# A change to a kernel

A Trainium2 kernel in Tile for eight cores. Each change is traced through the code before it is run; then its result is given, and at the end why.

## The inputs

From the reference program:

~~~python
kernel_name = 'mk_macaron_d1_jaxref_r4_24a286'
~~~

The reference program's inputs, by name, type and shape, before any split over the cores:

~~~text
L0_attn_x: bfloat16 [2, 2048, 256]
L0_attn_Wq: bfloat16 [256, 256]
L0_attn_bq: bfloat16 [256]
L0_attn_Wk: bfloat16 [256, 256]
L0_attn_bk: bfloat16 [256]
L0_attn_Wv: bfloat16 [256, 256]
L0_attn_bv: bfloat16 [256]
L0_attn_Wo: bfloat16 [256, 256]
L0_attn_bo: bfloat16 [256]
L0_ffn_gate_w: bfloat16 [16, 256]
L0_ffn_Wg: bfloat16 [16, 512, 256]
L0_ffn_Wu: bfloat16 [16, 512, 256]
L0_ffn_Wd: bfloat16 [16, 256, 512]
L0_ffn_Ws_g: bfloat16 [512, 256]
L0_ffn_Ws_u: bfloat16 [512, 256]
L0_ffn_Ws_d: bfloat16 [256, 512]
~~~

## The kernel

This version passes the check below. Parts that the changes do not touch are left out, as marked.

~~~python
import numpy as np
import ml_dtypes
import concourse.bass as bass
from concourse import mybir
from concourse.libnrt import (
    PhysicalAddress,
    get_dma_mask_from_physical,
    logical_to_physical_core_id,
)
from concourse.kernels.custom_comms.operand import DstId, remote_transfer
BF = mybir.dt.bfloat16
F32 = mybir.dt.float32
I32 = mybir.dt.int32
U32 = mybir.dt.uint32
U16 = mybir.dt.uint16
I16 = mybir.dt.int16
F16 = mybir.dt.float16
A = mybir.AluOpType
ACTF = mybir.ActivationFunctionType
AX = mybir.AxisListType
PSUM = bass.MemoryType.PSUM
P = 128
NT = 16
D = 256
FF = 512
T = 16
STEPS = (2048, 128, 8, 1, 16)
EPS = 1e-5
G4 = ("core_b", "hbm")
SAFE = 64.0
def input_shard_spec():
    return {
        "L0_attn_x": ("core_a", None, None),
        "L0_attn_Wq": (G4, None),
        "L0_attn_Wk": (G4, None),
        "L0_attn_Wv": (G4, None),
        "L0_attn_bq": (G4,),
        "L0_attn_bk": (G4,),
        "L0_ffn_Wg": (G4, None, None),
        "L0_ffn_Wu": (G4, None, None),
        "L0_ffn_Wd": (G4, None, None),
    }
def _consts():
# ... lines 44 to 50 left out
    f["iota16"] = np.tile(np.arange(16, dtype=np.float32), (P, 1))
# ... lines 52 to 56 left out
    f["onesb"] = ob
    f["ident"] = np.eye(P, dtype=np.float32)
    sel = np.zeros((P, P), np.float32)
    for m in range(P):
# ... lines 61 to 97 left out
    tok = np.tile(np.arange(16)[None, :] * P + p[:, None], (1, 4))
    row, exp = np.arange(P) // 4, np.arange(P) % 4
    same = (exp[:, None] == exp[None, 0:64]).astype(np.float32)
    above = same * (row[:, None] == row[None, 0:64] + 1)
# ... lines 102 to 104 left out
def _pack(d, np_dt):
    off, cols, c = {}, [], 0
    for k, v in d.items():
        off[k] = (c, v.shape[1])
        cols.append(v)
        c += v.shape[1]
    return off, np.concatenate(cols, 1).astype(np_dt), c
NODE = 128
NOSYNC = mybir.DependencyInfo(mybir.DependencyClass.NoSync, mybir.DependencyReason.SCHED_ONLY)
SYNC = mybir.DependencyInfo(mybir.DependencyClass.Sync, mybir.DependencyReason.DATA)
def _phys(lg, node_id):
    return logical_to_physical_core_id(lg, node_id, trn_type="TRN2")
def exchange(tc, sends, outs, expect, after=(), to=None):
    nc = tc.nc
    with tc.collective(
        replica_groups=[list(range(8))], shared_outs=outs, sems=len(outs), alternate_barrier_sems=True
    ) as cc:
        same = [_phys(l, 0) for l in range(NODE)] == [_phys(l, 1) for l in range(NODE)]
        for arm in tc.SwitchCoreId([mybir.EngineType.Pool], n=NODE if same else 4 * NODE):
            nid = arm.node_id_4 & 1
            ps = arm.pa.phys
            lg = next(l for l in range(NODE) if _phys(l, nid) == ps)
            me = lg % 8
            for i, piece in enumerate(sends(me)):
                taken = 0
                trs = []
                for dst_rank, dst, src, n in piece:
                    pd = _phys(lg - me + dst_rank, nid)
                    free = get_dma_mask_from_physical(ps, pd) & ~taken
                    mine = [e for e in range(16) if free >> e & 1][:n]
                    assert len(mine) == n, (ps, pd, bin(free))
                    m = sum(1 << e for e in mine)
                    taken |= m
                    pa = PhysicalAddress.from_phys(pd)
                    trs.append(
                        remote_transfer(
                            dst_ids=[DstId(rid=pa.rid, pnc=pa.pnc)],
                            dma_engine_mask=m,
                            remote_sem=cc.sems[i].sem,
                            src=src,
                            dst=dst,
                        )
                    )
                if trs:
                    sent = cc.remote_dma_fused(trs)
                    for d in after:
                        tc.add_manual_dep(sent.ins, d.name, SYNC, reason="sends what these accumulate")
                else:
                    cc.wait_entry_barrier(synchronizes=[])
            if to is not None and me == to:
                for i, o in enumerate(outs):
                    cc.wait_inc(cc.sems[i], expect, acquire=[o])
        if to is None:
            for i, o in enumerate(outs):
                cc.wait_inc(cc.sems[i], expect, acquire=[o])
def kernel(tc, ins, outs):
    nc = tc.nc
    V, S, G, PE, SP = nc.vector, nc.scalar, nc.gpsimd, nc.tensor, nc.sync
# ... lines 163 to 179 left out
    with es:
        cst = es.enter_context(tc.tile_pool(name="cst", bufs=1))
        pers = es.enter_context(tc.tile_pool(name="pers", bufs=1))
        x_sb = pers.tile([P, NT, D], BF, name="x_sb", tag="rec")
        xv = x.rearrange("(j p) d -> p j d", p=P)
        idb = cst.tile([P, P], BF, name="idb")
        SP.dma_start(out=idb[:], in_=idram[:])
        g_sb = cst.tile([16, D], BF, name="g_sb")
        S.dma_start(out=g_sb[:], in_=ins["L0_ffn_gate_w"][:])
        SP.dma_start(out=x_sb[:, 0:4], in_=xv[:, 0:4])
        S.dma_start(out=x_sb[:, 4:8], in_=xv[:, 4:8])
        SP.dma_start(out=x_sb[:, 8:12], in_=xv[:, 8:12])
        xload = S.dma_start(out=x_sb[:, 12:16], in_=xv[:, 12:16]).ins
        cb = cst.tile([P, bn], BF, name="cb")
        cf = cst.tile([P, fn], F32, name="cf")
        x_own = pers.tile([P, 4, D], BF, name="x_own")
        SP.dma_start(
            out=x_own[:],
            in_=x[bass.ds(own * 512, 512), :].rearrange("(a p) d -> p a d", p=P),
        )
        ch = cst.tile([P, hn], F16, name="ch")
        def F(k):
            o, n = foff[k]
            return cf[:, o : o + n]
        def B(k):
            o, n = boff[k]
            return cb[:, o : o + n]
        def H(k):
            o, n = hoff[k]
            return ch[:, o : o + n]
        ident = idb[:]
        iox = cst.tile([P, 2, 16, 32], I16, name="iox")
        thr16 = cst.tile([P, len(STEPS), T, 4], I16, name="thr16")
        mhalf = cst.tile([P, 4], F32, name="mhalf")
        G.memset(mhalf[:], -0.5)
        ones = cst.tile([P, P], BF, name="ones")
        V.memset(ones[:], 1.0)
        zero512 = cst.tile([P, 512], BF, name="zero512")
        V.memset(zero512[:], 0.0)
        rank_read = cst.tile([P, 1], BF, name="rank_read")
        V.tensor_copy(out=rank_read[:], in_=ones[:, bass.ds(own_v, 1)])
        wT = es.enter_context(tc.tile_pool(name="wT", bufs=1))
        sm = es.enter_context(tc.tile_pool(name="sm", bufs=2))
        work = es.enter_context(tc.tile_pool(name="work", bufs=2))
        wes = contextlib.ExitStack()
        wst = wes.enter_context(tc.tile_pool(name="wst", bufs=2))
        for o_, i_ in ((cf, fdram), (ch, hdram), (cb, bdram)):
            SP.dma_start(out=o_[:], in_=i_[:])
        def load(eng, out, in_):
            d = eng.dma_start(out=out, in_=in_)
            tc.add_manual_dep(d.ins, xload.name, SYNC, reason="the token rows come first")
        wgT = wT.tile([P, 4, 2, FF], BF, name="wgT")
        wuT = wT.tile([P, 4, 2, FF], BF, name="wuT")
        wdT = wT.tile([P, 4, 4, D], BF, name="wdT")
        wsgT = wT.tile([P, 2, FF], BF, name="wsgT")
        wsuT = wT.tile([P, 2, FF], BF, name="wsuT")
        wsdT = wT.tile([P, 4, D], BF, name="wsdT")
        def load_t(out, in_):
            d = SP.dma_start_transpose(out=out, in_=in_)
            tc.add_manual_dep(d.ins, xload.name, SYNC, reason="the token rows come first")
# ... lines 240 to 246 left out
        tab = [nc.dram_tensor(f"tab{i}", [2048, 264], U16) for i in range(2)]
        accd = [nc.dram_tensor(f"accd{i}", [2048, D], BF) for i in range(2)]
        zero = cst.tile([P, D], BF, name="zero")
        G.memset(zero[:], 0.0)
        wqkT = wT.tile([P, 2, 2, P], BF, name="wqkT")
        wvT = wT.tile([P, 2, 64], BF, name="wvT")
        woT = wT.tile([P, 4, D + 32], BF, name="woT")
        bqk_pad = wT.tile([P, 2], F32, name="bqk_pad")
        btot = wT.tile([1, D], BF, name="btot")
        gT = wT.tile([P, 2, 16], BF, name="gT")
        gTf = wT.tile([P, 2, 16], F32, name="gTf")
        gs = wT.tile([P, 16], F32, name="gs")
        def chain(after, inst):
            if after is not None:
                tc.add_manual_dep(inst.ins, after.name, NOSYNC, reason="the engine takes the work in this order")
            return inst.ins
        def ln_stats(src, n):
            st = sm.tile([P, n, 6], F32, name=f"st{n}")
            mv = sm.tile([P, n, 2], F32, name=f"mv{n}")
            sd = sm.tile([P, n], F32, name=f"sd{n}")
            r = sm.tile([P, n], F32, name=f"rstd{n}")
            q = 4 if n == NT else 2
            for j in range(n):
                V.bn_stats(out=st[:, j], in_=src[:, j])
                stats_done = V.bn_aggr(out=mv[:, j], in_=st[:, j]).ins
                if j % q == q - 1:
                    c = slice(j + 1 - q, j + 1)
                    i_ = G.tensor_scalar(out=sd[:, c], in0=mv[:, c, 1], scalar1=EPS, scalar2=None, op0=A.add)
                    if j >= q:
                        tc.add_manual_dep(i_.ins, powed.name, NOSYNC, reason="one after the other")
                    powed = G.tensor_tensor(out=r[:, c], in0=sd[:, c], in1=mhalf[:, 0:q], op=A.pow).ins
            return mv, r, stats_done, powed
        def neg_mean(mv, r, n, after):
            nm = sm.tile([P, n], F32, name=f"nm{n}")
            chain(after, V.scalar_tensor_tensor(out=nm[:], in0=mv[:, :, 0], scalar=-1.0, in1=r[:], op0=A.mult, op1=A.mult))
            return nm
        def warm(ps, n, after, **kw):
            t = ps.tile([P, 3, 512] if kw["tag"] == "S" else [P, 1, 512], F32, name="warm", **kw)[:, 0]
            for _ in range(n):
                after = chain(after, PE.matmul(t, ones[:], zero512[:], start=True, stop=True, skip_group_check=True))
            return after
        def transpose_w2(ps, src, dst, eng, after=None):
            t = ps.tile([P, 2, FF], BF, tag="tr", bufs=2, name="trt")
            for kd in range(2):
                for f in range(4):
                    after = chain(after, PE.transpose(t[:, kd, f * P : f * P + P], src[:, f, kd * P : kd * P + P], ident))
            eng(dst, t[:])
            return after
        def transpose_wd(ps, src, dst, eng, after=None):
            t = ps.tile([P, 4, D], BF, tag="tr", bufs=2, name="trt")
            for f in range(4):
                for kd in range(2):
                    after = chain(after, PE.transpose(t[:, f, kd * P : kd * P + P], src[:, kd, f * P : f * P + P], ident))
            eng(dst, t[:])
            return after
        def softmax16(lg, raw, mean, g_sum, rs, n):
            bc = lambda t: t.unsqueeze(2).to_broadcast([P, n, 16])
            V.tensor_tensor(out=lg, in0=bc(mean), in1=g_sum.unsqueeze(1).to_broadcast([P, n, 16]), op=A.mult)
            V.tensor_tensor(out=lg, in0=raw, in1=lg, op=A.subtract)
            mx = sm.tile([P, n], F32, name=f"mx{n}")
# ... lines 307 to 310 left out
            sm_ = sm.tile([P, n], F32, name=f"sum{n}")
# ... lines 312 to 314 left out
        def topk(ps, sc, between):
            TH = lambda step: thr16[:, STEPS.index(step)]
            small = lambda name, dt=I16: sm.tile([P, NT, 4], dt, name=name)
            nbc = lambda n: n.unsqueeze(1).to_broadcast([P, NT, 4])
            key = small("key")
            V.tensor_scalar(out=key[:], in0=sc, scalar1=32768.0, scalar2=32767.0, op0=A.mult, op1=A.min)
            mm = None
            def count(k, hi, hstep, lo, lstep, TL, mm):
                ch = work.tile([P, NT, T, 4], BF, name="ch")
                cl = work.tile([P, NT, TL, 4], BF, name=f"cl{TL}")
                at_ = ps.tile([64, TL, 4], F32, tag="e", bufs=2, name="at_")
                v = None
                for j0, j1 in ((0, 10), (10, NT)):
                    v = chain(v, V.tensor_tensor(
                        out=ch[:, j0:j1], in0=hi[:, j0:j1].unsqueeze(2).to_broadcast([P, j1 - j0, T, 4]),
                        in1=TH(hstep).unsqueeze(1).to_broadcast([P, j1 - j0, T, 4]), op=A.is_ge,
# ... lines 331 to 333 left out
                for j0, j1 in ((0, 10), (10, NT)):
                    v = chain(v, V.tensor_tensor(
                        out=cl[:, j0:j1], in0=lo[:, j0:j1].unsqueeze(2).to_broadcast([P, j1 - j0, TL, 4]),
                        in1=TH(lstep)[:, 0:TL].unsqueeze(1).to_broadcast([P, j1 - j0, TL, 4]), op=A.is_ge,
                    ))
                    for j in range(j0, j1):
                        mm = chain(mm, PE.matmul(
                            at_[:].rearrange("p t e -> p (t e)"), ch[:, j].rearrange("p t e -> p (t e)"),
                            cl[:, j].rearrange("p t e -> p (t e)"), start=(j == 0), stop=(j == NT - 1),
                        ))
                ats = sm.tile([64, TL, 4], F16, name=f"ats{TL}")
# ... lines 345 to 347 left out
                cnt = ps.tile([64, TL, 4], F32, tag="e", bufs=2, name="cnt")
                mm = chain(mm, PE.matmul(cnt[:], H("here")[0:64], ats[:], start=True, stop=False))
                mm = chain(mm, PE.matmul(
                    cnt[:], H("above")[0:64], ats[:, 0:1].to_broadcast([64, TL, 4]), start=False, stop=True
                ))
                ind = sm.tile([64, TL, 4], F16, name=f"ind{TL}")
                tot = sm.tile([64, 1], F16, name="tot")
# ... lines 355 to 358 left out
                n = ps.tile([P, 4], F32, tag="e", bufs=2, name="n")
                mm = chain(mm, PE.matmul(n[:], tot[:].to_broadcast([64, P]), H("exp")[0:64], start=True, stop=True))
                return n[:], between(k, mm, v)
            nib = small("nib")
            V.tensor_scalar(out=nib[:], in0=key[:], scalar1=15 * 128, scalar2=None, op0=A.bitwise_and)
# ... lines 364 to 370 left out
            def low(step, src, dst):
                def f(v):
                    return dst, chain(v, V.tensor_scalar(out=dst[:], in0=src[:], scalar1=step, scalar2=None, op0=A.bitwise_and))
                return f
            fine1 = small("fine1", F32)
# ... lines 376 to 382 left out
            M = sm.tile([P, 4, 2, NT], BF, name="M")
# ... lines 384 to 388 left out
            run = sm.tile([P, P], BF, name="run")
            V.tensor_tensor_scan(out=run[:], data0=F("half"), data1=mf, initial=0.0, op0=A.mult, op1=A.add)
            cs = ps.tile([P, P], F32, tag="e", bufs=2, name="cs")
            PE.matmul(cs[:], B("trim1"), mf, start=True, stop=False)
            mm = PE.matmul(cs[:], ones[:], run[:], start=False, stop=True).ins
            rank = sm.tile([P, 4, 2, NT], F32, name="rank")
            V.tensor_tensor(out=rank[:].rearrange("p e c j -> p (e c j)"), in0=cs[:], in1=mf, op=A.mult)
            pos = sm.tile([P, 4, NT], I16, name="pos")
            V.scalar_tensor_tensor(out=pos[:], in0=rank[:, :, 0], scalar=-1.0, in1=rank[:, :, 1], op0=A.add, op1=A.add)
            return pos, mm
        def route(ps, pos, e0):
            pf = pos[:, e0 : e0 + 2].rearrange("p e j -> p (e j)")
            dig = sm.tile([P, 2, 32], I16, name="dig")
            for i, m in enumerate((-16, 15)):
                V.tensor_scalar(out=dig[:, i], in0=pf, scalar1=m, scalar2=None, op0=A.bitwise_and)
            hot = work.tile([P, 2, 16, 32], F16, name="hot", bufs=2)
# ... lines 405 to 408 left out
            Bl = work.tile([P, 16, 32], F16, name="Bl", bufs=2)
# ... lines 410 to 412 left out
            t16 = ps.tile([16, 2, 16], F32, tag="e", bufs=2, name="t16")
# ... lines 414 to 417 left out
            t16s = sm.tile([16, 32], F16, name="t16s")
            V.tensor_copy(out=t16s[:], in_=t16[:].rearrange("p a b -> p (a b)"))
            sp = ps.tile([P, 2, 32], F32, tag="e", bufs=2, name="sp")
            for k in range(2):
                spread = PE.matmul(sp[:, k], H("spread")[0:16, k * P : k * P + P], t16s[:], start=True, stop=True)
            pr = sm.tile([P, 4, 16], F32, name="pr")
# ... lines 424 to 427 left out
            idx = sm.tile([P, 2, 2], I32, name="idx", bufs=4)
            with nc.allow_low_precision("a sum with one nonzero term"):
                last = V.tensor_reduce(out=idx[:].rearrange("p k e -> p (k e)"), in_=pr[:], axis=AX.X, op=A.add)
            return idx, last.ins, spread.ins
        def ffn(ps, stage, sc, xs, xo, base, done, between=None, idle=None, nwarm=0):
            def glu_half(xT, wg, wu, n, h, f0, after):
                step = 512 // n
                gp = ps.tile([P, step, n], F32, tag="g", bufs=2, name="gp")
                up = ps.tile([P, step, n], F32, tag="u", bufs=2, name="up")
                for w, o in ((wg, gp), (wu, up)):
                    for f in range(step):
                        for kd in range(2):
                            after = chain(after, PE.matmul(
                                o[:, f], w[:, kd, (f0 + f) * P : (f0 + f + 1) * P], xT[:, kd], start=(kd == 0), stop=(kd == 1),
                            ))
                ga = work.tile([P, step, n], BF, name="ga", bufs=3)
# ... lines 444 to 446 left out
            hs = work.tile([P, 4, 512], BF, name="hs", bufs=1)
            half = []
            def shared_piece(i, after):
                f0 = i // 2
                if i % 2 == 0:
                    half[:] = [
                        ps.tile([P, 512], F32, tag="g", bufs=2, name="gp"), ps.tile([P, 512], F32, tag="u", bufs=2, name="up")
                    ]
                for kd in range(2):
                    after = chain(after, PE.matmul(
                        half[i % 2][:], (wsgT, wsuT)[i % 2][:, kd, f0 * P : f0 * P + P], xs[:, kd], start=(kd == 0), stop=(kd == 1),
                    ))
                if i % 2:
                    ga = work.tile([P, 2, 256], BF, name="ga", bufs=3)
# ... lines 461 to 465 left out
            def shared_mult(after):
                while late:
                    f0, gv, up = late.pop()
                    chain(after, V.scalar_tensor_tensor(out=hs[:, f0], in0=gv, scalar=0.5, in1=up[:], op0=A.mult, op1=A.mult))
            if between is None:
                def between(k, after, compared):
                    shared_mult(compared)
                    for i in (2 * k, 2 * k + 1):
                        after = shared_piece(i, after)
                    return warm(ps, 1, after, tag="tr", bufs=2)
            pos, sorted_ = topk(ps, sc, between)
            mm = sorted_
            shared_mult(mm)
            xg = []
            idxs = []
            for e0 in (0, 2):
                idx, routed, PE_last = route(ps, pos, e0)
                idxs += [idx[:, :, 0:1], idx[:, :, 1:2]]
                for e in range(2):
                    for k in range(2):
                        t = work.tile([P, 264], U16, name="xg", bufs=8)
# ... lines 487 to 496 left out
            else:
                mm = warm(ps, 14, PE_last, tag="g", bufs=2)
            def rows(e, mm, dv):
                tp = ps.tile([P, 2, 256], BF, tag="tr", bufs=2, name="tp")
                for kd in range(2):
                    for k in range(2):
                        mm = chain(
                            mm, PE.transpose(tp[:, kd, k * P : k * P + P], xg[2 * e + k][:, kd * P : kd * P + P].bitcast(BF), ident)
                        )
                xgT = work.tile([P, 2, 256], BF, name="xgT")
                return mm, chain(dv, V.tensor_copy(out=xgT[:], in_=tp[:])), xgT
            scat = []
            def down(e, h, mm):
                o = [ps.tile([P, D], F32, tag="e", bufs=2, name="eop") for _ in range(2)]
                for k in range(2):
                    for f in range(4):
                        mm = chain(mm, PE.matmul(o[k][:], h[:, f, k * P : k * P + P], wdT[:, e, f], start=(f == 0), stop=(f == 3)))
                for k in range(2):
                    w = xg[2 * e + k][:, 256:264].bitcast(F32)[:, e : e + 1]
                    eo = work.tile([P, D], BF, name="eo", bufs=4)
# ... lines 517 to 523 left out
                    for o_ in scat[2 * e - 2 : 2 * e] if e else []:
                        tc.add_manual_dep(sd, o_.name, SYNC, reason="accumulates after the previous expert")
# ... lines 526 to 528 left out
            for e in range(4):
                h = work.tile([P, 4, 256], BF, name="he", bufs=2)
# ... lines 531 to 540 left out
                elif e < 3:
                    tc.add_manual_dep(dv2, dv.name, NOSYNC, reason="the next rows are ready sooner")
# ... lines 543 to 545 left out
            acc = pers.tile([P, 4, D], F32, name="acc")
            for a2 in range(2):
                o = ps.tile([P, 2, D], F32, tag="e", bufs=2, name="so")
                for a in range(2):
                    for f in range(4):
                        last = PE.matmul(
                            o[:, a], hs[:, f, (2 * a2 + a) * P : (2 * a2 + a + 1) * P], wsdT[:, f],
                            start=(f == 0), stop=(f == 3),
                        ).ins
                V.tensor_tensor(out=acc[:, 2 * a2 : 2 * a2 + 2], in0=o[:], in1=base[:, 2 * a2 : 2 * a2 + 2], op=A.add)
            last = idle(last) or last
            if nwarm:
                warm(ps, nwarm, last, tag="g", bufs=2)
            rec = pers.tile([P, 2, 4, 2, D], BF, name="rec", tag="rec")
            def sends(me):
                b0 = me - me % 4
                return [
                    [
                        (
                            b0 + w, rec[:, a2, me % 4],
                            accd[stage][512 * w + 256 * a2 : 512 * w + 256 * a2 + 256, :].rearrange("(a p) d -> p a d", p=P), 4,
                        )
                        for w in range(4)
                    ]
                    for a2 in range(2)
                ]
            exchange(tc, sends, [rec[:, 0], rec[:, 1]], 16, scat[-2:])
            for a2 in range(2):
                o = ps.tile([P, 2, D], F32, tag="e", bufs=2, name="rs")
                for s in range(4):
                    PE.matmul(
                        o[:].rearrange("p a d -> p (a d)"), ident,
                        rec[:, a2, s].rearrange("p a d -> p (a d)"),
                        start=(s == 0), stop=(s == 3),
                    )
                done(a2, o[:], acc[:, 2 * a2 : 2 * a2 + 2])
        with tc.tile_pool(name="ps1", bufs=1, space=PSUM) as ps, tc.tile_pool(name="f1", bufs=1) as f1:
            warm(ps, 7, None, tag="g", bufs=2)
            g0 = ps.tile([P, 2, 16], BF, tag="tr", bufs=2, name="g0")
            for kd in range(2):
                PE.transpose(g0[:, kd], g_sb[:, kd * P : kd * P + P], ident[0:16, 0:16])
            S.copy(out=gT[:], in_=g0[:])
            S.copy(out=gTf[:], in_=g0[:])
            g1 = ps.tile([P, 16], F32, tag="e", bufs=2, name="g1")
            for kd in range(2):
                PE.matmul(g1[:], ones[:], gT[:, kd], start=(kd == 0), stop=(kd == 1))
            S.copy(out=gs[:], in_=g1[:])
            raw = ps.tile([P, NT, 16], F32, tag="e", bufs=2, name="raw")
            for q in range(4):
                t = ps.tile([P, 2, 512], BF, tag="tr", bufs=2, name="xt")
                for kd in range(2):
                    for j in range(4):
                        PE.transpose(t[:, kd, j * P : j * P + P], x_sb[:, 4 * q + j, kd * P : kd * P + P], ident)
                xT = work.tile([P, 2, 512], BF, name="xT")
                S.copy(out=xT[:], in_=t[:])
                for j in range(4):
                    for kd in range(2):
                        lastraw = PE.matmul(raw[:, 4 * q + j], xT[:, kd, j * P : j * P + P], gT[:, kd], start=(kd == 0), stop=(kd == 1)).ins
                warm(ps, 1, lastraw, tag="g", bufs=2)
            warm(ps, 24, lastraw, tag="g", bufs=2)
            mv, rs, _, pow16 = ln_stats(x_sb, NT)
            i_ = chain(pow16, G.tensor_copy(out=thr16[:].rearrange("p k t e -> p (k t e)"), in_=F("thr")))
            lg = f1.tile([P, NT, 16], F32, name="lg")
            sc1 = f1.tile([P, NT, 4], F32, name="sc1")
            ssum, scaled = softmax16(lg[:], raw[:], mv[:, :, 0], gs[:], rs[:], NT)
            V.tensor_tensor(
                out=sc1[:], in0=lg[:, :, bass.ds(own_v * 4, 4)], in1=ssum[:].unsqueeze(2).to_broadcast([P, NT, 4]), op=A.mult
            )
            nm = neg_mean(mv, rs, NT, scaled)
            tabs = work.tile([P, NT, 264], U16, name="tabs", tag="st", bufs=1)
            G.tensor_copy(out=tabs[:, :, 256:264].bitcast(F32), in_=sc1[:])
            for j in range(NT):
                o_ = tabs[:, j, 0:256].bitcast(BF)
# ... lines 619 to 626 left out
            wq_sb = wst.tile([64, 3, D], BF, name="wq_sb", bufs=1)
            for i, n in enumerate(("Wq", "Wk", "Wv")):
                SP.dma_start(out=wq_sb[:, i], in_=ins["L0_attn_" + n][:])
            bqk = wst.tile([64, 2], BF, name="bqk", bufs=1)
            SP.dma_start(out=bqk[:, 0:1], in_=ins["L0_attn_bq"][:].unsqueeze(1))
            SP.dma_start(out=bqk[:, 1:2], in_=ins["L0_attn_bk"][:].unsqueeze(1))
            bv_sb = wst.tile([P, 2], BF, name="bv_sb", bufs=1)
            SP.dma_start(out=bv_sb[:], in_=ins["L0_attn_bv"][:].rearrange("(k p) -> p k", p=P))
            bo_sb = wst.tile([1, D], BF, name="bo_sb", bufs=1)
            SP.dma_start(out=bo_sb[:], in_=ins["L0_attn_bo"][:].unsqueeze(0))
            wo_nat = wst.tile([P, 2, D], BF, name="wo_nat", bufs=1)
            SP.dma_start(out=wo_nat[:], in_=ins["L0_attn_Wo"][:].rearrange("(k p) i -> p k i", p=P))
            xno = f1.tile([P, 4, D], U16, name="xno")
            G.tensor_copy(out=xno[:], in_=tabs[:, bass.ds(own_g * 4, 4), 0:256])
            for i, k in enumerate(("iota256", "iota16")):
                chain(tabbed, G.tensor_copy(out=iox[:, i], in_=F(k).unsqueeze(2).to_broadcast([P, 16, 32])))
            xnoT = f1.tile([P, 2, 512], BF, name="xnoT")
            def between(k, after, compared):
                return warm(ps, 5, after, tag="tr", bufs=2)
            def xno_late(after):
                t = ps.tile([P, 2, 512], BF, tag="tr", bufs=2, name="xt")
                for kd in range(2):
                    for a in range(4):
                        after = chain(after, PE.transpose(t[:, kd, a * P : a * P + P], xno[:, a, kd * P : kd * P + P].bitcast(BF), ident))
                S.copy(out=xnoT[:], in_=t[:])
                return xnoT[:], warm(ps, 4, after, tag="tr", bufs=2)
            btb = pers.tile([P, D], F32, name="btb")
            def attention_weights(last):
                for i in range(2):
                    t = ps.tile([P, 2, P], F32, tag="e", bufs=2, name="wqp")
                    for kd in range(2):
                        PE.matmul(t[:, kd], wq_sb[:, i, kd * P : kd * P + P], B("permq")[0:64], start=True, stop=True)
                    S.copy(out=wqkT[:, i], in_=t[:])
                t = ps.tile([P, 2, 64], F32, tag="e", bufs=2, name="wvp")
                for kd in range(2):
                    PE.matmul(t[:, kd], wq_sb[:, 2, kd * P : kd * P + P], ident[0:64, 0:64], start=True, stop=True)
                S.copy(out=wvT[:], in_=t[:])
                t = ps.tile([P, 2], F32, tag="e", bufs=2, name="bqp")
                PE.matmul(t[:], B("permq")[0:64], bqk[:], start=True, stop=True)
                V.tensor_copy(out=bqk_pad[:], in_=t[:])
                wop = wst.tile([P, 2, 16, 32], BF, name="wop", bufs=1)
                V.memset(wop[:], 0.0)
                V.tensor_copy(out=wop[:, :, :, 0:16], in_=wo_nat[:].rearrange("p k (h i) -> p k h i", i=16))
                for s in range(4):
                    t = ps.tile([P, D], BF, tag="tr", bufs=2, name="wot")
                    for k in range(2):
                        PE.transpose(t[:, k * P : k * P + P], wop[:, k, 4 * s : 4 * s + 4].rearrange("p h i -> p (h i)"), ident)
                    S.copy(out=woT[:, s, 0:D], in_=t[:])
                t = ps.tile([P, 4, 16], F32, tag="e", bufs=2, name="wogp")
                for s in range(4):
                    for k in range(2):
                        PE.matmul(
                            t[:, s], wop[:, k, 4 * s : 4 * s + 4].rearrange("p h i -> p (h i)"), gT[:, k], start=(k == 0), stop=(k == 1)
                        )
                V.tensor_copy(out=woT[:, :, D : D + 16], in_=t[:])
                V.tensor_tensor(out=woT[:, :, D + 16 : D + 32], in0=t[:], in1=woT[:, :, D : D + 16], op=A.subtract)
                wnT = wst.tile([P, 2, D], BF, name="wnT", bufs=1)
                t = ps.tile([P, 2, D], BF, tag="tr", bufs=2, name="wnt")
                for ki in range(2):
                    for ko in range(2):
                        PE.transpose(t[:, ki, ko * P : ko * P + P], wo_nat[:, ko, ki * P : ki * P + P], ident)
                S.copy(out=wnT[:], in_=t[:])
                t = ps.tile([1, D], F32, tag="e", bufs=2, name="btp")
                for ki in range(2):
                    PE.matmul(t[:], bv_sb[:, ki : ki + 1], wnT[:, ki], start=(ki == 0), stop=(ki == 1))
                V.tensor_tensor(out=btot[:], in0=t[:], in1=bo_sb[:], op=A.add)
                t = ps.tile([P, D], F32, tag="e", bufs=2, name="btb")
                last = PE.matmul(t[:], ones[0:1, :], btot[:], start=True, stop=True).ins
                S.copy(out=btb[:], in_=t[:])
                return last
            x1e = pers.tile([P, 4, D + 32], F32, name="x1e")
            x1 = x1e[:, :, 0:D]
            G.memset(x1e[:, :, D + 16 : D + 32], 0.0)
            def done1(a2, o, acc):
                V.tensor_tensor(out=x1[:, 2 * a2 : 2 * a2 + 2], in0=o, in1=acc, op=A.add)
            ffn(ps, 0, sc1[:], None, xno_late, x_own, done1, between, attention_weights, 10)
            mv1, rs1, stats1, powed1 = ln_stats(x1, 4)
            xn1 = f1.tile([P, 4, D], BF, name="xn1")
            for a in range(4):
                i_ = V.tensor_scalar(
                    out=xn1[:, a], in0=x1[:, a], scalar1=mv1[:, a, 0:1], scalar2=rs1[:, a : a + 1], op0=A.subtract, op1=A.mult
                )
                chain(stats1, i_)
            xn1T = pers.tile([P, 2, 512], BF, name="xn1T")
            for a2 in range(2):
                t = ps.tile([P, 2, 256], BF, tag="tr", bufs=2, name="xt")
                for a in range(2):
                    for kd in range(2):
                        last = PE.transpose(t[:, kd, a * P : a * P + P], xn1[:, 2 * a2 + a, kd * P : kd * P + P], ident).ins
                copied = S.copy(out=xn1T[:, :, 256 * a2 : 256 * a2 + 256], in_=t[:]).ins
            table = cst.tile([P, 1], F32, name="table")
            chain(copied, S.activation(out=table[:], in_=ones[:, 0:1], func=ACTF.Exp))
            for a in range(4):
                chain(powed1, G.tensor_tensor(out=x1[:, a], in0=x1[:, a], in1=btb[:], op=A.add))
            last = warm(ps, 10, last, tag="g", bufs=2)
            x1T = f1.tile([P, 2, 512], F32, name="x1T")
            for kd in range(2):
                t = ps.tile([P, 512], F32, tag="tr", bufs=2, name="x1t")
                for a in range(4):
                    last = chain(last, PE.transpose(t[:, a * P : a * P + P], x1[:, a, kd * P : kd * P + P], F("ident")))
                S.copy(out=x1T[:, kd], in_=t[:])
            last = warm(ps, 3, last, tag="g", bufs=2)
            t = ps.tile([P, 4, 16], F32, tag="e", bufs=2, name="x1g")
            for a in range(4):
                for kd in range(2):
                    last = chain(last, PE.matmul(t[:, a], x1T[:, kd, a * P : a * P + P], gTf[:, kd], start=(kd == 0), stop=(kd == 1)))
            S.copy(out=x1e[:, :, D : D + 16], in_=t[:])
            warm(ps, 4, last, tag="g", bufs=2)
        wes.close()
        xall = pers.tile([P, 4, 2, 512], BF, name="xall", tag="part")
        exchange(
            tc,
            lambda me: [[
                (me - me % 4 + w, xall[:, me % 4].rearrange("p k t -> p (k t)"), xn1T[:].rearrange("p k t -> p (k t)"), 4)
                for w in range(4)
            ]],
            [xall[:]],
            16,
        )
        recy = pers.tile([P, 4, 512], BF, name="recy")
        with tc.tile_pool(name="at", bufs=1) as at:
            ropet = work.tile([P, 2048], F32, name="ropet", tag="st", bufs=1)
            for h in range(4):
                SP.dma_start(out=ropet[32 * h : 32 * h + 32], in_=rdram[:])
            Qt = at.tile([P, 2048], BF, name="Qt")
            Kt = at.tile([P, 2048], BF, name="Kt")
            Vt = at.tile([P, NT, 4, 32], BF, name="Vt")
            V.memset(Vt[:], 1.0)
            yT = at.tile([P, 4, 512], BF, name="yT")
            def qkv_v(ps, o):
                tv = ps.tile([P, 4, 64], F32, tag="O", bufs=2, name="tv")
                for a in range(4):
                    for kd in range(2):
                        PE.matmul(tv[:, a], xall[:, o, kd, a * P : a * P + P], wvT[:, kd], start=(kd == 0), stop=(kd == 1))
                return V.tensor_copy(out=Vt[:, 4 * o : 4 * o + 4, :, 0:16], in_=tv[:].rearrange("p a (h i) -> p a h i", i=16))
            rotated = {}
            def proj(o, i, t):
                for kd in range(2):
                    PE.matmul(t, wqkT[:, i, kd], xall[:, o, kd], start=(kd == 0), stop=(kd == 1))
                tr = at.tile([P, 512], BF, name="qkr", bufs=3)
                rotated[o, i] = tr
                return V.scalar_tensor_tensor(
                    out=tr[:], in0=t, scalar=bqk_pad[:, i : i + 1], in1=ropet[:, o * 512 : o * 512 + 512], op0=A.add, op1=A.mult,
                )
            def rope(o, i, t, act=False):
                tb = slice(o * 512, o * 512 + 512)
                PE.matmul(t, B("msum"), rotated[o, i][:], start=True, stop=True)
                if i == 1:
                    return V.tensor_scalar(out=Kt[:, tb], in0=t, scalar1=F("onesb"), scalar2=None, op0=A.add)
                if act:
                    return S.copy(out=Qt[:, tb], in_=t)
                return V.tensor_copy(out=Qt[:, tb], in_=t)
            def steps(ps, o):
                spare = lambda: ps.tile([P, 512], F32, tag="O", bufs=2, name="pj1")[:]
                return [
                    lambda: proj(o, 0, spare()), lambda: rope(o, 0, spare()),
                    lambda: proj(o, 1, spare()), lambda: rope(o, 1, spare()), lambda: qkv_v(ps, o),
                ]
            def groups_of(q0, w):
                d = q0 // P
                if w == 512:
                    bk = [[(kt, h, 0, 0, 512)] for kt in range(d + 1) for h in range(4)]
                    bk += [[(d + 1, h, 0, 128, 384), (d + 3, h, 384, 384, 128)] for h in range(4)]
                    bk += [[(d + 2, h, 0, 256, 256)] for h in range(4)]
                else:
                    bk = [[(kt, h, 0, 0, 256), (kt + 1, h, 256, 0, 256)] for kt in range(0, d, 2) for h in range(4)]
                    bk += [[(d, h, 0, 0, 256), (d + 1, h, 256, 128, 128)] for h in range(4)]
                n = len(bk) - 4
                return [bk[i : min(i + 3, n)] for i in range(0, n, 3)] + [bk[n : n + 2], bk[n + 2 :]]
            CHUNKS = ((0, 512), (512, 512), (1024, 512), (1536, 256), (1792, 256))
            def attention(ps, before):
                def emit_s(q0, g):
                    t = ps.tile([P, 3, 512], F32, tag="S", bufs=2, name="St")
                    for n, bank in enumerate(g):
                        for kt, h, off, c0, w in bank:
                            PE.matmul(
                                t[:, n, off : off + w], Kt[32 * h : 32 * h + 32, kt * P : kt * P + P],
# ... lines 804 to 808 left out
                    p = at.tile([P, 3, 512], BF, name="Pt", bufs=6)
# ... lines 810 to 823 left out
                def norm(q0, w, O):
                    if w == 512:
                        oc = at.tile([P, w], F32, name="oc", bufs=1)
                        V.tensor_copy(out=oc[:], in_=O[:])
                        O = oc
                    dn = at.tile([P, w], F32, name=f"dn{w}", bufs=1)
                    V.stream_shuffle(dn[:], O[:, 0:w], [16 + i % 16 for i in range(32)])
                    rd = at.tile([P, w], F32, name=f"rd{w}", bufs=1)
                    for c in range(0, w, 256):
                        V.reciprocal(out=rd[:, c : c + 256], in_=dn[:, c : c + 256])
                    c = q0 % 512
                    V.tensor_tensor(out=yT[:, q0 // 512, c : c + w], in0=O[:, 0:w], in1=rd[:], op=A.mult)
# ... lines 836 to 849 left out
                def dummy(o, n):
                    for _ in range(n):
                        PE.matmul(o, ones[:], zero512[:, 0 : o.shape[-1]], start=False, stop=False, skip_group_check=True)
# ... lines 853 to 855 left out
                def flush(keep):
                    last = None
                    while len(pend) >= 4 + keep:
                        last = emit_pv(pend[0][0], pend[0][1], [(b_, p_) for _, _, b_, p_, _ in pend[:4]], pend[0][4])
                        del pend[:4]
                    return last if not pend else None
                for c, (q0, w) in enumerate(CHUNKS):
                    O = ps.tile([P, 512], F32, tag="O", bufs=2, name="O")
                    for n, g in enumerate(groups_of(q0, w)):
                        for f in before.get((c, n), ()):
                            done = f()
                            if done is not None:
                                chain(masks[-2], done)
                        pend += [(q0, w, b_, p_, O) for b_, p_ in emit_s(q0, g)]
                        flush(3 if c == 4 and n >= 8 else 7)
                        if live and not before.get((c, n)):
                            dummy(live[0][0][:, 0 : live[0][1]], 2 * (512 // live[0][1]))
                last = flush(0)
                return lambda n: warm(ps, n, last, tag="S", bufs=2)
            flag = at.tile([1, 1], I32, name="flag")
            sqs = at.tile([P, 4, 2, 512], BF, name="sqs")
            guard_t = {}
            def squares(c):
                for i, t in enumerate((Qt, Kt)):
                    v = t[:, c * 512 : c * 512 + 512]
                    G.tensor_tensor(out=sqs[:, c, i], in0=v, in1=v, op=A.mult)
            def norms(ps):
                n2 = ps.tile([P, 512], F32, tag="O", bufs=2, name="n2")
                for c in range(4):
                    for i, w in enumerate(("lq", "lk")):
                        PE.matmul(n2[32 * c : 32 * c + 32], B(w), sqs[:, c, i], start=(i == 0), stop=(i == 1), skip_group_check=True)
                guard_t["m"] = at.tile([P, 1], F32, name="n2m")
                V.tensor_reduce(out=guard_t["m"][:], in_=n2[:], axis=AX.X, op=A.max)
            def guard(ps):
                nt = ps.tile([1, P], F32, tag="O", bufs=2, name="n2t")
                PE.transpose(nt[:], guard_t["m"][:], F("ident"))
                n8 = at.tile([1, 32], F32, name="n8")
                V.tensor_reduce(out=n8[:], in_=nt[:].rearrange("p (c k) -> p k c", c=4), axis=AX.X, op=A.max)
                n4 = at.tile([1, 4], F32, name="n4")
                V.tensor_tensor(out=n4[:], in0=n8[:, 0:4], in1=n8[:, 4:8], op=A.mult)
                n1 = at.tile([1, 1], F32, name="n1")
                V.tensor_reduce(out=n1[:], in_=n4[:], axis=AX.X, op=A.max)
                V.tensor_scalar(out=flag[:], in0=n1[:], scalar1=(4.0 * SAFE) ** 2, scalar2=None, op0=A.is_gt)
            def true_max():
                with tc.tile_pool(name="psm", bufs=1, space=PSUM) as ps:
                    red = at.tile([P, 64, 4], F32, name="red")
                    V.memset(red[:], -1e30)
                    for h in range(4):
                        for qt in range(NT):
                            for c in range(qt // 4 + 1):
                                n = min(4, qt + 1 - 4 * c) * P
                                t = ps.tile([P, 512], F32, tag="m", bufs=4, name="mt")
# ... lines 908 to 916 left out
                    mneg = at.tile([P, 64], F32, name="mneg")
                    V.tensor_reduce(out=mneg[:], in_=red[:], axis=AX.X, op=A.max)
                    V.tensor_scalar(out=mneg[:], in0=mneg[:], scalar1=-1.0, scalar2=None, op0=A.mult)
                    for i in range(3):
                        hb = at.tile([P, 64], BF, name="hb", bufs=1)
                        V.tensor_copy(out=hb[:], in_=mneg[:])
                        V.tensor_tensor(out=mneg[:], in0=mneg[:], in1=hb[:], op=A.subtract)
                        t = ps.tile([64, P], BF, tag="m", bufs=4, name="mtt")
                        PE.transpose(t[:], hb[:], ident)
                        hs_ = at.tile([64, P], BF, name="hs_", bufs=1)
                        V.tensor_copy(out=hs_[:], in_=t[:])
# ... lines 928 to 931 left out
            with tc.tile_pool(name="ps3", bufs=1, space=PSUM) as ps:
                t3 = [ps.tile([P, 3, 512], F32, tag="S", bufs=2, name="pj") for _ in range(2)]
                for i in (1, 0):
                    proj(0, i, t3[i][:, 0])
                busy = lambda i, n: [
                    PE.matmul(t3[i][:, 2], ones[:], zero512[:], start=True, stop=True, skip_group_check=True) for _ in range(n)
                ]
# ... lines 939 to 941 left out
                rope(0, 0, t3[0][:, 1], True)
                busy(0, 2)
                chain(keyed, qkv_v(ps, 0))
                s1, s2, s3 = steps(ps, 1), steps(ps, 2), steps(ps, 3)
                keep_warm = attention(
                    ps,
                    {
                        (0, 0): [lambda: chain(keyed, s1[0]()) and None],
                        (0, 2): [s1[1]],
                        (0, 3): [s1[2]],
                        (1, 0): [s1[3], lambda: squares(0), lambda: squares(1)],
                        (1, 1): [s1[4]],
                        (1, 3): [s2[0]],
                        (1, 4): [s2[1]],
                        (1, 6): [s2[2]],
                        (1, 7): [s2[3]],
                        (1, 9): [s2[4]],
                        (2, 0): [lambda: squares(2)],
                        (2, 2): [s3[0]],
                        (2, 4): [s3[1]],
                        (2, 6): [s3[2]],
                        (2, 8): [s3[3]],
                        (2, 10): [s3[4]],
                        (2, 12): [lambda: squares(3)],
                        (3, 5): [lambda: norms(ps)],
                        (3, 7): [lambda: guard(ps)],
                    },
                )
                keep_warm(14)
            bad = nc.values_load(flag[0:1, 0:1], min_val=0, max_val=1)
            with tc.If(bad):
                true_max()
                with tc.tile_pool(name="ps5", bufs=1, space=PSUM) as ps:
                    attention(ps, {})
            exchange(
                tc,
                lambda me: [[(me - me % 4 + w, recy[:, me % 4], yT[:, w], 4) for w in range(4)]],
                [recy[:]],
                16,
            )
        with tc.tile_pool(name="ps4", bufs=1, space=PSUM) as ps, tc.tile_pool(name="f2", bufs=1) as f2:
            x2e = pers.tile([P, 4, D + 32], F32, name="x2e")
            x2 = x2e[:, :, 0:D]
            warm(ps, 5, None, tag="tr", bufs=2)
            for a in range(4):
                o = ps.tile([P, D + 32], F32, tag="e" if a % 2 == 0 else "u", bufs=2, name="wo")
                for s in range(4):
                    last = PE.matmul(o[:], recy[:, s, a * P : a * P + P], woT[:, s], start=(s == 0), stop=(s == 3))
                V.tensor_tensor(out=x2e[:, a], in0=o[:], in1=x1e[:, a], op=A.add)
            warm(ps, 22, last.ins, tag="g", bufs=2)
            lp = f2.tile([P, 4, 16], F32, name="lp")
            V.tensor_tensor(out=lp[:], in0=x2e[:, :, D : D + 16], in1=x2e[:, :, D + 16 : D + 32], op=A.add)
            mv2, rs2, stats2, _ = ln_stats(x2, 4)
            lg2 = f2.tile([P, 4, 16], F32, name="lg2")
            ssum, scaled = softmax16(lg2[:], lp[:], mv2[:, :, 0], gs[:], rs2[:], 4)
            scs = pers.tile([P, 4, 4, 4], F32, name="scs")
# ... lines 998 to 1001 left out
            scr = pers.tile([P, 4, 4, 4], F32, name="scr")
            xr = pers.tile([P, 4, 4, D], BF, name="xr", tag="rec")
            nm2 = neg_mean(mv2, rs2, 4, scaled)
            xn2b = pers.tile([P, 4, D], BF, name="xn2b")
            for a in range(4):
# ... lines 1007 to 1014 left out
                tc.add_manual_dep(i_.ins, scored.name, NOSYNC, reason="the scores are sent first")
            exchange(
                tc,
                lambda me: [[
                    (me - me % 4 + w, scr[:, me % 4].rearrange("p a e -> p (a e)"), scs[:, w].rearrange("p a e -> p (a e)"), 4)
                    for w in range(4)
# ... lines 1021 to 1024 left out
            exchange(
                tc,
                lambda me: [[
                    (me - me % 4 + w, xr[:, me % 4].rearrange("p a d -> p (a d)"), xn2b[:].rearrange("p a d -> p (a d)"), 4)
                    for w in range(4)
# ... lines 1030 to 1033 left out
            t = ps.tile([P, 2, 512], BF, tag="tr", bufs=2, name="xt")
            for kd in range(2):
                for a in range(4):
                    PE.transpose(t[:, kd, a * P : a * P + P], xn2b[:, a, kd * P : kd * P + P], ident)
            xn2Tb = f2.tile([P, 2, 512], BF, name="xn2Tb")
            S.copy(out=xn2Tb[:], in_=t[:])
            t2v = tab[1][:].rearrange("(j p) c -> p j c", p=P)
            SP.dma_start(out=t2v[:, :, 0:256], in_=xr[:].rearrange("p o a d -> p (o a) d").bitcast(U16))
            sc2 = scr[:].rearrange("p o a e -> p (o a) e")
            S.dma_start(out=t2v[:, :, 256:264], in_=sc2.bitcast(U16))
            yall = work.tile([P, 8, 4, D], BF, name="yall", tag="st", bufs=1)
            yb = pers.tile([P, 4, D], BF, name="yb")
            ov = out.rearrange("(r a p) d -> p r a d", r=8, p=P)
            def done2(a2, o, acc):
                a = slice(2 * a2, 2 * a2 + 2)
                V.tensor_tensor(out=yb[:, a], in0=o, in1=acc, op=A.add)
                exchange(
                    tc,
                    lambda me: [[(0, yall[:, me, a].rearrange("p a d -> p (a d)"), yb[:, a].rearrange("p a d -> p (a d)"), 8)] if me else []],
                    [yall[:, :, a]], 7 * 8, to=0,
                )
            ffn(ps, 1, sc2, xn2Tb[:], None, x2, done2, None, lambda last: None if chain(last, V.memset(yall[:], 0.0)) else None, 22)
            for a2 in range(2):
                a = slice(2 * a2, 2 * a2 + 2)
# ... lines 1058 to 1061 left out
~~~

## The check

Each version is built for the chip and then run in the instruction-level simulator with its race detector on. The run must end, and the outputs must be finite and agree with the reference within bounds. A version can fail by a data race, a semaphore race, a deadlock, NaN or inf, wrong values, a read of memory that it has not written, or a refusal by the build. The simulator fills memory that was never written with NaN and refuses most reads of bytes that still belong to an earlier tile. Tile gives a tile its slot at its first write; tiles of one tag take their slots in the order in which the code first writes them, while other ready work may be reordered; a deadlock over slots is found when the kernel is built. The race detector takes semaphore waits and drains, with what follows from them, as order. Queue order serves between TensorE's matmuls and transposes, except in the row-tile case below; on another engine it does not order a compute instruction's write after an earlier compute instruction's read, whatever the distance. It also counts as data races, when nothing orders them, two engines on one PSUM bank and 32-partition quadrant, reads included; two matmuls from different row tiles of one tiling mode into one bank and quadrant; and two Pool instructions in which different Q7 cores both read or both write the same 16 partitions, the cores being counted from each operand's start partition. A wait on an engine's compute instruction covers its earlier compute instructions. Most reads of SBUF or PSUM bytes last written under another tensor's name are refused, padding included.

## Change 1, to the kernel above

~~~diff
--- before.py
+++ after.py
@@ -699,7 +699,7 @@
             G.memset(x1e[:, :, D + 16 : D + 32], 0.0)
             def done1(a2, o, acc):
                 V.tensor_tensor(out=x1[:, 2 * a2 : 2 * a2 + 2], in0=o, in1=acc, op=A.add)
-            ffn(ps, 0, sc1[:], None, xno_late, x_own, done1, between, attention_weights, 10)
+            ffn(ps, 0, sc1[:], None, xno_late, x_own, done1, between, attention_weights, 16)
             mv1, rs1, stats1, powed1 = ln_stats(x1, 4)
             xn1 = f1.tile([P, 4, D], BF, name="xn1")
             for a in range(4):
@@ -718,20 +718,7 @@
             chain(copied, S.activation(out=table[:], in_=ones[:, 0:1], func=ACTF.Exp))
             for a in range(4):
                 chain(powed1, G.tensor_tensor(out=x1[:, a], in0=x1[:, a], in1=btb[:], op=A.add))
-            last = warm(ps, 10, last, tag="g", bufs=2)
-            x1T = f1.tile([P, 2, 512], F32, name="x1T")
-            for kd in range(2):
-                t = ps.tile([P, 512], F32, tag="tr", bufs=2, name="x1t")
-                for a in range(4):
-                    last = chain(last, PE.transpose(t[:, a * P : a * P + P], x1[:, a, kd * P : kd * P + P], F("ident")))
-                S.copy(out=x1T[:, kd], in_=t[:])
-            last = warm(ps, 3, last, tag="g", bufs=2)
-            t = ps.tile([P, 4, 16], F32, tag="e", bufs=2, name="x1g")
-            for a in range(4):
-                for kd in range(2):
-                    last = chain(last, PE.matmul(t[:, a], x1T[:, kd, a * P : a * P + P], gTf[:, kd], start=(kd == 0), stop=(kd == 1)))
-            S.copy(out=x1e[:, :, D : D + 16], in_=t[:])
-            warm(ps, 4, last, tag="g", bufs=2)
+            warm(ps, 16, last, tag="g", bufs=2)
         wes.close()
         xall = pers.tile([P, 4, 2, 512], BF, name="xall", tag="part")
         exchange(
@@ -776,6 +763,18 @@
                 if act:
                     return S.copy(out=Qt[:, tb], in_=t)
                 return V.tensor_copy(out=Qt[:, tb], in_=t)
+            x1T = {}
+            def x1_turn(ps, kd):
+                t = ps.tile([P, 512], F32, tag="O", bufs=2, name="x1t")
+                for a in range(4):
+                    PE.transpose(t[:, a * P : a * P + P], x1[:, a, kd * P : kd * P + P], F("ident"))
+                x1T[kd] = at.tile([P, 512], F32, name="x1T", tag=("dn512", "rd512")[kd], bufs=1)
+                V.tensor_copy(out=x1T[kd][:], in_=t[:])
+            def x1_score(ps, a):
+                t = ps.tile([P, 512], F32, tag="O", bufs=2, name="x1g")
+                for kd in range(2):
+                    PE.matmul(t[:, 0:16], x1T[kd][:, a * P : a * P + P], gTf[:, kd], start=(kd == 0), stop=(kd == 1))
+                V.tensor_copy(out=x1e[:, a, D : D + 16], in_=t[:, 0:16])
             def steps(ps, o):
                 spare = lambda: ps.tile([P, 512], F32, tag="O", bufs=2, name="pj1")[:]
                 return [
@@ -963,7 +962,13 @@
                         (2, 8): [s3[3]],
                         (2, 10): [s3[4]],
                         (2, 12): [lambda: squares(3)],
+                        (3, 1): [lambda: x1_turn(ps, 0)],
+                        (3, 3): [lambda: x1_turn(ps, 1)],
                         (3, 5): [lambda: norms(ps)],
+                        (4, 1): [lambda: x1_score(ps, 0)],
+                        (4, 2): [lambda: x1_score(ps, 1)],
+                        (4, 4): [lambda: x1_score(ps, 2)],
+                        (4, 5): [lambda: x1_score(ps, 3)],
                         (3, 7): [lambda: guard(ps)],
                     },
                 )
~~~

### Trace

1. The hunks, in order.
 - `ffn(..., 10)` becomes `16`: six more warm matmuls in tag "g", PSUM pool ps1.
 - The x1 transpose and score block is removed: f1 tile `x1T`, PSUM tags "tr" and "e", writes of `x1e[:, :, D:D+16]`. In its place stands `warm(ps, 16, last, tag="g", bufs=2)`.
 - `x1_turn` and `x1_score` are new. Their PSUM tiles take tag "O" (2 bufs). Their SBUF tiles are `[P, 512]` F32 in pool `at`, tags "dn512" and "rd512", 1 buf each.
 - `before` gains (3,1) and (3,3) for the two turns, and (4,1), (4,2), (4,4), (4,5) for the four scores.

2. Warm counts. `warm` takes one [P,1,512] F32 tile of tag "g" (one bank) and runs n complete start/stop matmuls on `ones` and `zero512`. The count alters neither shape nor slot. At the second site `last` is the final transpose's instruction, which `chain` accepts. This closes on `start=True, stop=True` in the loop.

3. Who writes the moved operands? `x1` is `x1e[:, :, 0:D]` in `pers`, written by `done1` and by the Pool adds of `btb`, both in code before attention. `gTf` is in `wT`, written by `S.copy(out=gTf[:], in_=g0[:])`. `wes.close()` closes only `wst`, so both outlive the move. `x1e[:, a, D:D+16]` is written for a = 0..3, and its reader `V.tensor_tensor(out=x2e[:, a], ... in1=x1e[:, a])` comes later in code. That coverage closes if the scores run.

4. Operand rules. The transposes are F32 into an F32 PSUM tile of 512 columns, one 2 KiB bank. VectorE copies PSUM to SBUF in F32. The score matmul has K=128, M=128, N=16, both operands F32, and writes 16 columns of one bank. The Trainium skill's PSUM page allows one output of up to a bank and VectorE reads of PSUM. Legal.

5. Are all hooks reached? Chunk 3 has q0=1536, w=256, d=12: 6*4=24 banks plus 4 makes 28, with n=24, so 8 groups of three plus two of two: indices 0..9. Chunk 4 has d=14: 28+4=32, n=28, so 10 groups plus two: indices 0..11. Keys (3,1), (3,3), (4,1), (4,2), (4,4), (4,5) all exist. The dict order, with (3,7) after (4,5), has no effect, since lookup is by `before.get((c, n), ())`.

6. When is chunk 2 finished relative to (3,1)? `before` runs ahead of `emit_s`, then `flush(7)` removes 4 entries while `len(pend) >= 11`. Taking one entry per bank, which fits `for b_, p_ in emit_s(q0, g)` and removal by four heads, chunk 0 has 12 banks, chunk 1 has 28 and chunk 2 has 44, total 84. After flushes the length lies in 7..10 and has the remainder of 84 modulo 4, so 8 remain, all of chunk 2.
 - (3,0): 8+3=11, flush four, 7 left (four of chunk 2).
 - (3,1): `x1_turn(ps, 0)` first; then 7+3=10, no flush.
 - (3,2): 10+3=13, flush four, 9 left. This is the last of chunk 2.
 - (3,3): `x1_turn(ps, 1)` first; then 12, flush four of chunk 3.
 The body of `emit_pv`, which presumably calls `norm` with a chunk's final four, is left out. `norm` needs complete `O`, so for chunk 2 it cannot precede that last flush at (3,2).

7. Which tiles share "dn512" and "rd512"? `norm` for w=512 has `dn = at.tile([P, w], F32, name=f"dn{w}", bufs=1)` and `rd` likewise, with names "dn512" and "rd512" and no explicit tag. The new code names exactly those tags with the same shape and `bufs=1`, so one slot each is shared, taking the tile's name as its default tag. Chunks 3 and 4 have w=256 and use dn256 and rd256.

8. Order of first writes on those slots, from step 6:
 - dn512: dn(c0), dn(c1), x1T[0] at (3,1), dn(c2) at (3,2).
 - rd512: rd(c0), rd(c1), rd(c2) at (3,2), x1T[1] at (3,3).
 Is this harmful, or only a delay? dn(c2) is `V.stream_shuffle(dn[:], ...)`. It must wait until x1T[0] is released, that is until the last score matmul with kd=0, at (4,5). rd(c2) is `V.reciprocal(out=rd..., in_=dn...)`, so it waits for dn(c2). x1T[1] needs rd(c2) released after `V.tensor_tensor(out=yT..., in1=rd[:])`. Each score has a kd=1 matmul that reads x1T[1].

9. Could reordering free x1T[0] without x1T[1], with all four kd=0 matmuls run first? Each score takes a fresh "O" tile and there are two slots. The x1g tile of a=0 is released only after its `V.tensor_copy`, which reads the kd=1 result, and that needs x1T[1]. Four x1g tiles cannot all be open in two slots: that of a=2 needs at least one of a=0, a=1 released. So the last reader of x1T[0], at a=3, lies behind x1T[1] on any schedule. In fact O(c3) also holds a slot at (4,1), which is tighter still.

10. The circle: dn(c2) waits for x1T[0]'s release; that waits for score 3; that waits for score 0's kd=1 matmul; that waits for x1T[1]; that waits for rd(c2)'s release; that waits for dn(c2). No line breaks it. Copying `O` to `oc` frees chunk 2's PSUM slot but not the dn512 slot.

11. Remaining place: "O" slots for the turns. At (3,1), O(c2) holds one slot and x1t takes the other before O(c3) is first written at (3,3). x1t[0] is released by its copy into x1T[0], whose slot was freed by chunk 1's norm. This closes by itself. The If branch's `attention(ps, {})` comes after and adds nothing.

12. Weighing. Operands, coverage and PSUM use hold. The crossing of dn512 and rd512 around chunk 2's norm is a closed cycle on every schedule, found when slots are assigned at build, before values or races matter. What is unseen is where `emit_pv` calls `norm` and how many entries `emit_s` returns; a norm later than (3,3) would reverse the rd512 order and leave that circle open. The forecast is a deadlock over slots.

Verdict before the run: it deadlocks (chance of passing: 8 in 100).

### Result

The version deadlocked.

~~~text
concourse.bass_interp.DeadlockException: Deadlock detected!
Tile dn512_3206 (needed by I-3207, InstStreamShuffle from kernel.py::829) is waiting for a slot of tag 'dn512' (without tag= or offset=, a tile's tag is its name) of pool 'at' (bufs=1); all of that tag's slots are held by x1T_3180.
Tile x1g_3393 (needed by I-3394, InstMatmult from kernel.py::776) is waiting for a slot of tag 'O' of pool 'ps3' (bufs=2); all of that tag's slots are held by x1g_3380, x1t_3212.
Tile Pt_3481 (needed by I-3482, InstActivation from kernel.py::810) is waiting for a slot of tag 'Pt' (without tag= or offset=, a tile's tag is its name) of pool 'at' (bufs=6); all of that tag's slots are held by Pt_3366, Pt_3391, Pt_3404, Pt_3426, Pt_3451, Pt_3472.
Tile St_3516 (needed by I-3517, InstMatmult from kernel.py::801) is waiting for a slot of tag 'S' of pool 'ps3' (bufs=2); all of that tag's slots are held by St_3474, St_3495.
If the tiles on a line above must be live at the same time, raise bufs= for their tag or give some of them another tag.
Core 0, ins I-3209, InstReciprocal from kernel.py::832 deadlocked waiting for instruction I-3207, InstStreamShuffle from kernel.py::829 to complete in instruction I-3209
Core 0, ins I-3210, InstReciprocal from kernel.py::832 deadlocked waiting for instruction I-3207, InstStreamShuffle from kernel.py::829 to complete in instruction I-3210
Core 0, ins I-3211, InstTensorTensor from kernel.py::834 deadlocked waiting for instruction I-3210, InstReciprocal from kernel.py::832 to complete in instruction I-3211
Core 0, ins I-3211, InstTensorTensor from kernel.py::834 deadlocked waiting for instruction I-3209, InstReciprocal from kernel.py::832 to complete in instruction I-3211
Core 0, ins I-3218, InstTensorCopy from kernel.py::772 deadlocked waiting for instruction I-3209, InstReciprocal from kernel.py::832 to start in instruction I-3218
[cut]
~~~

## Trying a fix

Steps 8 and 10 found it. The message confirms it: dn512_3206, for stream_shuffle I-3207, waits for x1T_3180, and copy I-3218 of the turn holding x1t_3212 waits for reciprocal I-3209. Both turns must follow chunk 2's norm, which needs no extra space; the hook (3, 1) is the fault.

~~~diff
--- before.py
+++ after.py
@@ -963,6 +963,6 @@
                         (2, 10): [s3[4]],
                         (2, 12): [lambda: squares(3)],
-                        (3, 1): [lambda: x1_turn(ps, 0)],
-                        (3, 3): [lambda: x1_turn(ps, 1)],
+                        (3, 3): [lambda: x1_turn(ps, 0)],
+                        (3, 4): [lambda: x1_turn(ps, 1)],
                         (3, 5): [lambda: norms(ps)],
                         (4, 1): [lambda: x1_score(ps, 0)],
~~~

Numbers 3206 to 3211 precede x1t_3212, so chunk 2's norm comes before hook (3, 3). Both its SBUF tiles then precede the x1T tiles, and chunks 3 and 4 use the 256 tags. The new risk lies in the two "O" slots: the running chunk's `O` keeps one, while turns, norms, guard and scores take turns in the other, each released by its own reader. The left-out emit_pv and a second hidden fault remain smaller risks. Chance of passing: 87 in 100.

The patched version passed the check.

The run confirms that turns at (3, 3) and (3, 4) close no circle; the patched version was not run on a chip. It cures the fault by moving the first turn behind chunk 2's norm, from (3, 1) to (3, 3); the second, already behind it, moves from (3, 3) to (3, 4). "Both turns must follow" is too strong: tags of their own are another way, untested for space. "Both its SBUF tiles" means `dn` and `rd`; `norm` also makes `oc`. The left-out `emit_pv` stayed a named risk.

## Why change 1 failed

The deciding rule comes from the message and the text of the check: a tag with `bufs=1` has one slot, given in the code order of first writes, and a tile without a tag uses its name. Before the change only `norm` wrote "dn512" and "rd512", so each chunk released both before the next, and the transposed x1 had its own tile in `f1`.

On a chip. The build stops while the instructions are being ordered, so no program exists and nothing reaches a chip.

The trace in hindsight. The forecast was right. Step 8 decided it, by setting the first writes on "dn512" and "rd512" in order, and step 10 closed the circle. Step 9's side remark on O(c3) describes code order at (4, 1); by the stall the "O" slots are held by x1g_3380 and x1t_3212, so O(c3) had likely been released by later work taken early. Steps 6 and 12 rested on the left-out `emit_pv` and `emit_s`. The result settles the doubt that mattered: dn512_3206 lies between x1T_3180 and x1t_3212, so `norm` of chunk 2 does come between the two turns. The patched version passed with the score hooks unmoved.

To carry over. When a new tile borrows a `bufs=1` tag from a delayed pipeline stage, count in which trip that stage's last use is really emitted. If two borrowed tags are needed together, check that both borrowings fall on the same side of that use.
